# A change to a kernel

A Trainium2 kernel in Tile. Each change is traced through the code before it is run; then its result is given, and at the end why.

## The inputs

From the reference program:

~~~python
kernel_name = 'mk_adaln_d2_jaxref_r8_fb59f9'
~~~

The reference program's inputs, by name, type and shape:

~~~text
L0_attn_x: float32 [32, 256, 128]
L0_attn_w_dk: float32 [128, 128]
L0_attn_b_dk: float32 [128]
L0_attn_w_dv: float32 [128, 128]
L0_attn_b_dv: float32 [128]
L0_attn_w_uk: float32 [128, 128]
L0_attn_b_uk: float32 [128]
L0_attn_w_uv: float32 [128, 128]
L0_attn_b_uv: float32 [128]
L0_attn_w_o: float32 [128, 128]
L0_attn_b_o: float32 [128]
L0_ffn_gate_w: float32 [128, 8]
L0_ffn_w1: float32 [8, 128, 512]
L0_ffn_w2: float32 [8, 512, 128]
L0_ffn_w3: float32 [8, 128, 512]
L0_c: float32 [32, 128]
L0_wmod: float32 [128, 768]
L1_attn_in_proj_w: float32 [512, 128]
L1_attn_out_proj_w: float32 [128, 256]
L1_attn_conv_w_f: float32 [256, 4]
L1_attn_conv_b_f: float32 [256]
L1_attn_x_proj_w_f: float32 [40, 256]
L1_attn_dt_w_f: float32 [256, 8]
L1_attn_dt_b_f: float32 [256]
L1_attn_A_log_f: float32 [256, 16]
L1_attn_D_f: float32 [256]
L1_attn_conv_w_b: float32 [256, 4]
L1_attn_conv_b_b: float32 [256]
L1_attn_x_proj_w_b: float32 [40, 256]
L1_attn_dt_w_b: float32 [256, 8]
L1_attn_dt_b_b: float32 [256]
L1_attn_A_log_b: float32 [256, 16]
L1_attn_D_b: float32 [256]
L1_attn_ln1_g: float32 [128]
L1_attn_ln1_b: float32 [128]
L1_attn_ln_g: float32 [128]
L1_attn_ln_b: float32 [128]
L1_attn_kan_coef: float32 [2, 128, 128, 8]
L1_ffn_gate_w: float32 [128, 8]
L1_ffn_gate_b: float32 [8]
L1_ffn_w1: float32 [8, 128, 512]
L1_ffn_b1: float32 [8, 512]
L1_ffn_w2: float32 [8, 512, 128]
L1_ffn_b2: float32 [8, 128]
L1_c: float32 [32, 128]
L1_wmod: float32 [128, 768]
~~~

## The kernel

This version passes the check below. Parts that the changes do not touch are left out, as marked.

~~~python
import math
from contextlib import ExitStack
import numpy as np
import concourse.bacc as bacc
import concourse.bass as bass
import concourse.tile as tile
from concourse import mybir
from concourse.bass_utils import run_bass_kernel_spmd
from concourse.masks import make_identity, make_upper_triangular
F32 = mybir.dt.float32
U32 = mybir.dt.uint32
AF = mybir.ActivationFunctionType
ALU = mybir.AluOpType
AX = mybir.AxisListType
PSUM = bass.MemoryType.PSUM
DRAM = bass.MemoryType.DRAM
P = 128
D = 128
T = 256
H = 16
DH = 8
HP = 32
E = 8
FF = 512
NF = FF // P
CAP = 80
SLOTS = E * CAP
CH = 16
BLOCKS = 2 * CH + E - 1
ROW = 2 * FF + NF * D
DI = 256
# ... lines 32 to 50 stand in the diff
    COLS[_name] = (_at, _n)
NCOLS = sum(n for _, n in COLS.values())
def body(ctx: ExitStack, tc: tile.TileContext, a: dict, out: bass.AP):
    nc = tc.nc
    n_b = a["x"].shape[0]
    n_t = n_b * T // P
    n_p = n_b // 2
    def pool(stack, name, bufs=1, space=None):
        return stack.enter_context(tc.tile_pool(name=name, bufs=bufs, **({"space": space} if space else {})))
    const = pool(ctx, "const")
    res = pool(ctx, "res")
    scratch = pool(ctx, "scratch", space=DRAM)
    ident = const.tile([P, P], F32, tag="ident", name="ident")
    make_identity(nc, ident)
    mhalf = const.tile([P, 4], F32, tag="mhalf", name="mhalf")
    nc.gpsimd.memset(mhalf[:], -0.5)
    halfpi = const.tile([P, 1], F32, tag="halfpi", name="halfpi")
    nc.gpsimd.memset(halfpi[:], math.pi / 2)
    cols = const.tile([P, NCOLS], F32, tag="cols", name="cols")
    nc.sync.dma_start(cols[:], a["cols"])
    def col(name, i=0, n=1):
        at = COLS[name][0] + i
        return cols[:, at : at + n]
    iota_e = const.tile([P, E], F32, tag="iota_e", name="iota_e")
    nc.gpsimd.iota(iota_e[:], pattern=[[1, E]], base=0, channel_multiplier=0, allow_small_or_imprecise_dtypes=True)
    xs = []
    x_in = a["x"].rearrange("b (h p) d -> p (b h) d", p=P)
    for p in range(n_p):
        xt = res.tile([P, 4, D], F32, tag=f"x{p}", name=f"x{p}")
        nc.sync.dma_start(xt[:], x_in[:, 4 * p : 4 * p + 4, :])
        xs.append(xt)
    mods = []
    with ExitStack() as st:
        mp = pool(st, "modp", 2)
        mps = pool(st, "modps", 2, PSUM)
        for layer in range(2):
            wmod = mp.tile([P, MOD], F32, tag="wmod", name="wmod")
            nc.sync.dma_start(wmod[:], a[f"wmod{layer}"])
            cT = mp.tile([P, n_b], F32, tag="cT", name="cT")
            nc.sync.dma_start(cT[:], a[f"cT{layer}"])
            sc = mp.tile([P, n_b], F32, tag="sc", name="sc")
            nc.scalar.activation(sc[:], cT[:], AF.Silu)
            mod = mp.tile([n_b, MOD], F32, tag="mod", name="mod")
            for half in range(2):
                ps = mps.tile([n_b, MOD // 2], F32, tag="ps", name="ps")
                cut = slice(half * MOD // 2, (half + 1) * MOD // 2)
                nc.tensor.matmul(ps[:], sc[:], wmod[:, cut], start=True, stop=True)
                nc.vector.tensor_copy(mod[:, cut], ps[:])
            for which in (CA, CB):
                cut = mod[:, which * D : (which + 1) * D]
                nc.vector.tensor_scalar(cut, cut, 1.0, None, ALU.add)
            for which in (GA, GB):
                cut = mod[:, which * D : (which + 1) * D]
                sign = mp.tile([n_b, D], F32, tag="sign", name="sign")
                nc.vector.tensor_scalar(sign[:], cut, 0.0, 2.0, ALU.is_ge, ALU.mult)
                nc.vector.tensor_scalar(sign[:], sign[:], -1.0, None, ALU.add)
                size = mp.tile([n_b, D], F32, tag="size", name="size")
                nc.scalar.activation(size[:], cut, AF.Abs)
                nc.vector.tensor_scalar(size[:], size[:], 0.25, None, ALU.max)
                nc.vector.tensor_tensor(cut, sign[:], size[:], ALU.mult)
            mod_d = scratch.tile([n_b, MOD], F32, tag=f"mod{layer}", name=f"mod{layer}")
            nc.sync.dma_start(mod_d[:], mod[:])
            mods.append(mod_d)
    def norm(sp, to, src, eps, n=4):
        st6 = sp.tile([P, n, 6], F32, tag="st6", name="st6")
        mv = sp.tile([P, n, 2], F32, tag="mv", name="mv")
        for t in range(n):
            nc.vector.bn_stats(st6[:, t, :], src[:, t, :])
            nc.vector.bn_aggr(mv[:, t, :], st6[:, t, :])
        rstd = sp.tile([P, n], F32, tag="rstd", name="rstd")
        nc.vector.tensor_scalar(rstd[:], mv[:, :, 1], eps, None, ALU.add)
        nc.gpsimd.tensor_tensor(rstd[:], rstd[:], mhalf[:, :n], ALU.pow)
        for t in range(n):
            nc.vector.tensor_scalar(
                to[:, t, :], src[:, t, :], mv[:, t, 0:1], rstd[:, t : t + 1], ALU.subtract, ALU.mult
            )
    def per_row(mod, which, n):
        v = mod[:, :, which * D : (which + 1) * D]
        return v.unsqueeze(2).to_broadcast([P, n, 2, D])
    def tiles(t, n):
        return t.rearrange("p (b t) d -> p b t d", b=n)
    def transposed(ps, src, n):
        for t in range(n):
            nc.tensor.transpose(ps[:, t * P : (t + 1) * P], src[:, t, :], ident[:])
    with ExitStack() as st:
        wa = pool(st, "wa")
        pads = pool(st, "pads")
        sp = pool(st, "a_sp", 2)
        ap1 = pool(st, "a_1", 1)
        pp = pool(st, "a_p", 3)
        ps_s = pool(st, "a_pss", 3, PSUM)
        ps_m = pool(st, "a_psm", 2, PSUM)
# ... lines 143 to 145 left out
        rows = wa.tile([P, 3, D], F32, tag="rows", name="rows")
        nc.sync.dma_start(rows[:].rearrange("p a d -> p (a d)"), a["rows"].partition_broadcast(P))
# ... lines 148 to 152 left out
        for i in range(2):
# ... lines 154 to 158 left out
            padded.append(three)
        cosB = cosT[:].unsqueeze(2).to_broadcast([P, 4, H, DH])
# ... lines 161 to 172 left out
        def heads_transposed(to, pad, bb):
            ps = ps_s.tile([P, 2, 2 * T], F32, tag="s", name="s")
            for g in range(4):
                for t in range(2):
                    src = pad[:, 2 * bb + t, 4 * g : 4 * g + 4, :]
                    at = (g % 2) * T + t * P
                    nc.tensor.transpose(ps[:, g // 2, at : at + P], src.rearrange("p h d -> p (h d)"), ident[:])
            nc.scalar.copy(to[:].rearrange("p g t -> p (g t)"), ps[:].rearrange("p i t -> p (i t)"))
        def prepared(p):
            q_pad, k_pad, v_pad = padded[p % 2]
            mod = sp.tile([P, 2, 3 * D], F32, tag="mod", name="mod")
# ... lines 184 to 232 left out
        def maxima(b):
            bb = b % 2
            q_pad, k_pad, _ = padded[b // 2 % 2]
            kT = sp.tile([P, 4, T], F32, tag="kT", name="kT")
# ... lines 237 to 240 left out
            for g in range(4):
                for jp in range(2):
                    sc = unit(jp, g, qT, kT)
                    at = 4 * g + 2 * jp
# ... lines 245 to 256 left out
        def attended(b):
            p, bb = divmod(b, 2)
            kT, qmT = scored.pop(b)
            v_pad = padded[p % 2][2]
            x = xs[p][:, 2 * bb : 2 * bb + 2, :]
            oT = sp.tile([P, 4, T], F32, tag="oT", name="oT")
# ... lines 263 to 315 left out
        ready, scored = {}, {}
        def together(*work):
            work = [w for w in work if w is not None]
            while work:
                work = [w for w in work if next(w, work) is not work]
        together(prepared(0))
        ahead = None
        together(maxima(0))
        for b in range(n_b):
            p, bb = divmod(b, 2)
            if bb == 0:
                ahead = prepared(p + 1) if p + 1 < n_p else None
# ... lines 328 to 337 left out
    def first_max(pl, v, n=n_t):
# ... lines 339 to 342 left out
        at = wide(pl, n)
# ... lines 344 to 355 left out
        ps = ps_m.tile([P, 512], F32, tag="m", name="m")[:, : n * E]
# ... lines 357 to 373 left out
        ps = ps_m.tile([P, 512], F32, tag="m", name="m")[:, : n * E]
# ... lines 375 to 377 left out
    with ExitStack() as st:
        wb = pool(st, "wb")
        sp = pool(st, "b_sp", 2)
# ... lines 381 to 385 left out
        ps_m = pool(st, "b_psm", 2, PSUM)
# ... lines 387 to 399 left out
        for k in range(n_c):
# ... lines 401 to 405 left out
            rows_out.append(scratch.tile([BLOCKS * P, D], F32, tag=f"out{k}", name=f"out{k}"))
        def routed(k):
            lg = lgp.tile([P, CH, E], F32, tag="lg", name="lg")
            hs = []
            for i in range(CH // 4):
                p = k * CH // 4 + i
                mod = sp.tile([P, 2, 2 * D], F32, tag="mod", name="mod")
# ... lines 413 to 431 left out
            mag = wide(rt, CH)
# ... lines 433 to 471 left out
            at = wide(rt, CH)
            nc.vector.tensor_tensor(
                at[:], before[:].rearrange("p e t -> p t e"), within.rearrange("p (t e) -> p t e", e=E), ALU.add
            )
            rows_at = []
            for hot_i in (hot1, hot2):
                nc.vector.tensor_tensor(hot_i[:], hot_i[:], at[:], ALU.mult)
                row = thin(rt, CH)
                nc.vector.tensor_reduce(row[:], hot_i[:], AX.X, ALU.add)
                kk = f"row{next(names)}"
                row_u = rt.tile([P, CH], U32, tag=kk, name=kk)
                nc.vector.tensor_copy(row_u[:], row[:])
                rows_at.append(row_u)
            kk = f"past{next(names)}"
            past = rt.tile([P, BLOCKS, E], F32, tag=kk, name=kk)
            nc.vector.tensor_tensor(
                past[:],
                iota_k[:].unsqueeze(2).to_broadcast([P, BLOCKS, E]),
                upto[:].unsqueeze(1).to_broadcast([P, BLOCKS, E]),
                ALU.is_ge,
            )
            of = thin(rt, BLOCKS)
            nc.vector.tensor_reduce(of[:], past[:], AX.X, ALU.add)
            nc.vector.tensor_scalar(of[:], of[:], float(E - 1), float(P), ALU.min, ALU.mult)
            nc.vector.tensor_scalar(of[:], of[:], iota_p[:], None, ALU.add)
            kk = f"of{next(names)}"
            of_u = rt.tile([P, BLOCKS], U32, tag=kk, name=kk)
            nc.vector.tensor_copy(of_u[:], of[:])
            for t in range(CH):
                for row_u in rows_at:
                    nc.gpsimd.indirect_dma_start(
                        out=rows_in[k][:],
                        out_offset=bass.IndirectOffsetOnAxis(ap=row_u[:, t : t + 1], axis=0),
                        in_=hs[t // 4][:, t % 4, :],
# ... lines 506 to 508 left out
        def experts(k, of_u):
            for j in range(BLOCKS):
                w = actp.tile([P, ROW], F32, tag="w", name="w")
                nc.gpsimd.indirect_dma_start(
# ... lines 513 to 515 left out
                    in_offset=bass.IndirectOffsetOnAxis(ap=of_u[:, j : j + 1], axis=0),
                )
                h = actp.tile([P, D], F32, tag="hb", name="hb", bufs=4)
                nc.sync.dma_start(h[:], rows_in[k][j * P : (j + 1) * P, :])
                ps = ps_m.tile([P, 512], F32, tag="m", name="m")
                nc.tensor.transpose(ps[:, :P], h[:], ident[:])
# ... lines 522 to 525 left out
                for i, to in enumerate((pa, pb)):
                    for c in range(NF):
                        at = i * FF + c * P
                        nc.tensor.matmul(to[:, c, :], w[:, at : at + P], hT[:], start=True, stop=True)
                s = actp.tile([P, NF, P], F32, tag="s", name="s")
                nc.scalar.activation(s[:], pa[:], AF.Silu)
# ... lines 532 to 534 left out
                for c in range(NF):
                    at = 2 * FF + c * D
                    nc.tensor.matmul(po[:, :D], g[:, c, :], w[:, at : at + D], start=(c == 0), stop=(c == NF - 1))
                o = actp.tile([P, D], F32, tag="ob", name="ob")
                nc.scalar.copy(o[:], po[:, :D])
                nc.sync.dma_start(rows_out[k][j * P : (j + 1) * P, :], o[:])
        def combined(k, rows_at, mults):
            for i in range(CH // 4):
                p = k * CH // 4 + i
                mod = sp.tile([P, 2, D], F32, tag="gb", name="gb")
                for j in range(2):
                    nc.sync.dma_start(
                        mod[:, j, :], mods[0][2 * p + j, GB * D : (GB + 1) * D].partition_broadcast(P)
                    )
                acc = sp.tile([P, 4, D], F32, tag="acc", name="acc")
                for t in range(4):
                    at = slice(4 * i + t, 4 * i + t + 1)
                    for c in range(2):
                        got = gp.tile([P, D], F32, tag="got", name="got")
                        nc.gpsimd.indirect_dma_start(
# ... lines 555 to 557 left out
                            in_offset=bass.IndirectOffsetOnAxis(ap=rows_at[c][:, at], axis=0),
                        )
                        if c == 0:
                            nc.vector.tensor_scalar(acc[:, t, :], got[:], mults[c][:, at], None, ALU.mult)
                        else:
                            nc.vector.scalar_tensor_tensor(
                                acc[:, t, :], got[:], mults[c][:, at], acc[:, t, :], ALU.mult, ALU.add
                            )
                nc.vector.tensor_tensor(tiles(acc, 2), tiles(acc, 2), per_row(mod, 0, 2), ALU.mult)
                nc.vector.tensor_tensor(xs[p][:], xs[p][:], acc[:], ALU.add)
        ahead = routed(0)
        done = None
        for k in range(n_c):
            rows_at, mults, of_u = ahead
            if k + 1 < n_c:
                ahead = routed(k + 1)
            experts(k, of_u)
            if done is not None:
                combined(*done)
            done = k, rows_at, mults
        combined(*done)
    h2_d = [scratch.tile([P, 2, D], F32, tag=f"h2_{b}", name=f"h2_{b}") for b in range(n_b)]
    route = pool(ctx, "route")
    lg = route.tile([P, n_t, E], F32, tag="lg1", name="lg1")
    with ExitStack() as st:
# ... lines 583 to 783 stand in the diff
        sp = pool(st, "d_sp", 4)
        ps_m = pool(st, "d_psm", 2, PSUM)
        ps_d = pool(st, "d_psd", 1, PSUM)
        ps_h = pool(st, "d_psh", 2, PSUM)
        w1 = wd.tile([P, E, FF], F32, tag="w1", name="w1")
        nc.sync.dma_start(w1[:], a["w1_1"].rearrange("e d f -> d e f"))
        w2 = wd.tile([P, E, NF, D], F32, tag="w2", name="w2")
        nc.sync.dma_start(w2[:], a["w2_1"].rearrange("e (c f) d -> f e c d", f=P))
        b2 = wd.tile([P, E, D], F32, tag="b2", name="b2")
        nc.sync.dma_start(
            b2[:].rearrange("p e d -> p (e d)"), a["b2"].rearrange("e d -> (e d)").partition_broadcast(P)
        )
        gate_b = wd.tile([P, E], F32, tag="gate_b", name="gate_b")
        nc.sync.dma_start(gate_b[:], a["gate_b1"].partition_broadcast(P))
        iota_s = wd.tile([P, SLOTS], F32, tag="iota_s", name="iota_s")
# ... lines 799 to 802 left out
        nc.vector.tensor_tensor(pr[:], lg[:], gate_b[:].unsqueeze(1).to_broadcast([P, n_t, E]), ALU.add)
        top = thin(rt)
        nc.vector.tensor_reduce(top[:], pr[:], AX.X, ALU.max)
        nc.vector.tensor_tensor(pr[:], pr[:], over_e(top[:], n_t), ALU.subtract)
        nc.scalar.activation(pr[:], pr[:], AF.Exp)
# ... lines 808 to 812 left out
        run, _, ps = running(rt, ps_m, hot, n_t)
# ... lines 814 to 822 left out
        nc.vector.tensor_scalar(keep[:], pos[:], float(CAP), None, ALU.is_lt)
        nc.vector.tensor_tensor(cum[:], hot[:], iota_e[:].unsqueeze(1).to_broadcast([P, n_t, E]), ALU.mult)
        slot = thin(rt)
        nc.vector.tensor_reduce(slot[:], cum[:], AX.X, ALU.add)
        nc.vector.scalar_tensor_tensor(slot[:], slot[:], float(CAP), pos[:], ALU.mult, ALU.add)
        nc.vector.tensor_scalar(slot[:], slot[:], -float(SLOTS), None, ALU.add)
        nc.vector.tensor_tensor(slot[:], slot[:], keep[:], ALU.mult)
        nc.vector.tensor_scalar(slot[:], slot[:], float(SLOTS), None, ALU.add)
# ... lines 831 to 834 left out
        for b in range(n_b):
            h2 = sp.tile([P, 2, D], F32, tag="h2", name="h2")
            nc.sync.dma_start(h2[:], h2_d[b][:])
            for t in range(2):
# ... lines 839 to 841 left out
                for half, cut in ((0, slice(0, 512)), (1, slice(512, SLOTS))):
                    nc.tensor.matmul(
                        dp[:, half, : cut.stop - cut.start],
                        h2[:, t, :],
                        oh[:, cut],
# ... lines 847 to 856 left out
        for e in range(E):
            ph = ps_h.tile([P, NF, P], F32, tag="ph", name="ph")
            g = sp.tile([P, NF, CAP], F32, tag="g", name="g")
            for c in range(NF):
# ... lines 861 to 867 left out
                nc.scalar.activation(g[:, c, :], ph[:, c, :CAP], AF.Gelu_apprx_tanh, bias=col("b1", e * NF + c))
            po = ps_m.tile([P, 512], F32, tag="m", name="m")
# ... lines 870 to 875 left out
        for b in range(n_b):
            p, bb = divmod(b, 2)
            gb = sp.tile([P, D], F32, tag="gb", name="gb")
            nc.sync.dma_start(gb[:], mods[1][b, GB * D : (GB + 1) * D].partition_broadcast(P))
            y = sp.tile([P, 2, D], F32, tag="y", name="y")
            for t in range(2):
                i = 2 * b + t
                got = sp.tile([P, D], F32, tag="got", name="got")
                nc.gpsimd.indirect_dma_start(
# ... lines 885 to 887 left out
                    in_offset=bass.IndirectOffsetOnAxis(ap=idx[:, i : i + 1], axis=0),
                )
                nc.vector.scalar_tensor_tensor(y[:, t, :], got[:], gate[:, i : i + 1], gb[:], ALU.mult, ALU.mult)
            nc.vector.tensor_tensor(y[:], y[:], xs[p][:, 2 * bb : 2 * bb + 2, :], ALU.add)
            nc.sync.dma_start(out_t[:, 2 * b : 2 * b + 2, :], y[:])
def laid_out(v):
    def w(name):
        return np.asarray(v[name])
    def along(*arrays):
        return [np.ascontiguousarray(x.reshape(-1, P, *x.shape[1:]).swapaxes(0, 1)).reshape(P, -1) for x in arrays]
    both = ("f", "b")
    parts = {
        "b_dk": along(w("L0_attn_b_dk")),
        "b_dv": along(w("L0_attn_b_dv")),
        "ln1_g": along(w("L1_attn_ln1_g")),
        "ln1_b": along(w("L1_attn_ln1_b")),
        "ln_g": along(w("L1_attn_ln_g")),
# ... lines 905 to 911 stand in the diff
    )
    ang = np.arange(T, dtype=np.float32)[:, None] * inv[None, :]
    ang = np.concatenate([ang, ang], axis=-1).astype(np.float64)
    sign = np.where(np.arange(DH) < DH // 2, -1.0, 1.0)
    def table(x):
        x = x.astype(np.float32).reshape(T // P, P, DH).swapaxes(0, 1)
        return np.ascontiguousarray(np.concatenate([x, x], axis=1))
    arrays = {
        "x": w("L0_attn_x"),
        "cols": np.concatenate([c for n in COLS for c in parts[n]], axis=1),
        "rows": np.concatenate([w("L0_attn_b_uk"), w("L0_attn_b_uv"), w("L0_attn_b_o")]),
        "cos": table(np.cos(ang)),
        "sin": table(np.sin(ang) * sign),
        "gate_w0": w("L0_ffn_gate_w"),
        "moe0": np.concatenate(
            [
                w("L0_ffn_w1"),
                w("L0_ffn_w3"),
                w("L0_ffn_w2").reshape(E, NF, P, D).swapaxes(1, 2).reshape(E, P, NF * D),
# ... lines 931 to 940 stand in the diff
        "w1_1": w("L1_ffn_w1"),
        "w2_1": w("L1_ffn_w2"),
        "b2": w("L1_ffn_b2"),
    }
    for n in ("w_dk", "w_dv", "w_uk", "w_uv", "w_o"):
        arrays[n] = w(f"L0_attn_{n}")
    for layer in range(2):
        arrays[f"cT{layer}"] = w(f"L{layer}_c").T
        arrays[f"wmod{layer}"] = w(f"L{layer}_wmod")
    return {n: np.ascontiguousarray(x) for n, x in arrays.items()}
def program(arrays):
    nc = bacc.Bacc("TRN2", target_bir_lowering=False, num_devices=1)
    given = {
        n: nc.dram_tensor(f"in_{n}", x.shape, mybir.dt.from_np(x.dtype), kind="ExternalInput").ap()
# ... lines 955 to 965 left out
~~~

## The check

Each version is built for the chip and then run in the instruction-level simulator with its race detector on. The run must end, and the outputs must be finite and agree with the reference within bounds. A version can fail by a data race, a semaphore race, a deadlock, NaN or inf, wrong values, a read of memory that it has not written, or a refusal by the build. The simulator fills memory that was never written with NaN and refuses most reads of bytes that still belong to an earlier tile. Tile gives a tile its slot at its first write; tiles of one tag take their slots in the order in which the code first writes them, while other ready work may be reordered; a deadlock over slots is found when the kernel is built.

## Change 1, to the kernel above

~~~diff
--- before.py
+++ after.py
@@ -32,19 +32,21 @@
 NB = DI // P
 DS = 16
 DTR = 8
-XR = DTR + 2 * DS
 DC = 4
-SC = 8
+CG = P // DS
+RG = 32
+NQ = RG // CG
 GRID = 8
 MOD = 6 * D
 SA, CA, GA, SB, CB, GB = range(6)
 ROUND = 12582912.0
 BIG = 1.0e30
+MANUAL = {mybir.EngineType.PE, mybir.EngineType.Activation, mybir.EngineType.DVE, mybir.EngineType.Pool}
 TURN = 6.283185
 COLS = {}
 for _name, _n in (
     ("b_dk", 1), ("b_dv", 1),
-    ("conv_b", 2 * NB), ("dt_b", 2 * NB), ("D", 2 * NB), ("conv_w", 2 * NB * DC), ("A_log", 2 * NB * DS),
+    ("conv_b", 2 * NB), ("D", 2 * NB), ("A_log", 2 * NB * DS),
     ("ln1_g", 1), ("ln1_b", 1), ("ln_g", 1), ("ln_b", 1), ("b1", E * NF),
 ):
     _at = sum(n for _, n in COLS.values())
@@ -583,201 +585,387 @@
         wc = pool(st, "wc")
         sp = pool(st, "c_sp", 2)
         one = pool(st, "c_one", 1)
-        kp = pool(st, "c_kan", 2)
-        big = pool(st, "c_big", 2)
-        bcd = pool(st, "c_bcd", 4, DRAM)
-        ps_m = pool(st, "c_psm", 4, PSUM)
-        ps_y = pool(st, "c_psy", 4, PSUM)
+        big = pool(st, "c_big", 4)
+        ps_a = pool(st, "c_psa", 1, PSUM)
+        ps_u = pool(st, "c_psu", 2, PSUM)
+        ps_y = pool(st, "c_psy", 1, PSUM)
+        ps_m = pool(st, "c_psm", 1, PSUM)
+        y_bank = ps_y.tile([P, 2, T], F32, tag="y", name="y")
+        m_bank = ps_m.tile([P, 2, T], F32, tag="m", name="m")
+        turns = iter(range(10**6))
+        out_w = wc.tile([P, NB, D], F32, tag="out_w", name="out_w")
+        nc.sync.dma_start(out_w[:], a["out_wT"].rearrange("(n p) e -> p n e", p=P))
         in_w = wc.tile([P, 2 * DI], F32, tag="in_w", name="in_w")
         nc.sync.dma_start(in_w[:], a["in_wT"])
-        out_w = wc.tile([P, NB, D], F32, tag="out_w", name="out_w")
-        nc.sync.dma_start(out_w[:], a["out_wT"].rearrange("(n p) e -> p n e", p=P))
-        xp_w = wc.tile([P, 2, NB, XR], F32, tag="xp_w", name="xp_w")
-        dt_w = wc.tile([DTR, 2, DI], F32, tag="dt_w", name="dt_w")
+        taps = wc.tile([P, 2, NB, DC, P], F32, tag="taps", name="taps")
+        nc.sync.dma_start(taps[:].rearrange("p d n c k -> p (d n c k)"), a["conv_rows"].partition_broadcast(P))
         for d in range(2):
-            nc.sync.dma_start(xp_w[:, d], a["xp_wT"][d].rearrange("(n p) r -> p n r", p=P))
+            for n in range(NB):
+                nc.gpsimd.tensor_tensor(
+                    taps[:, d, n],
+                    taps[:, d, n],
+                    in_w[:, n * P : (n + 1) * P].unsqueeze(1).to_broadcast([P, DC, P]),
+                    ALU.mult,
+                )
+        xp_dt = wc.tile([P, 2, NB, DTR], F32, tag="xp_dt", name="xp_dt")
+        xp_bc = wc.tile([P, 2, NB, 2, P], F32, tag="xp_bc", name="xp_bc")
+        dt_w = wc.tile([DTR + 1, 2, DI], F32, tag="dt_w", name="dt_w")
+        for d in range(2):
+            nc.sync.dma_start(xp_dt[:, d], a["xp_dtT"][d].rearrange("(n p) r -> p n r", p=P))
+            nc.sync.dma_start(
+                xp_bc[:, d].rearrange("p n i r -> p n (i r)"), a["xp_bcT"][d].rearrange("(n p) r -> p n r", p=P)
+            )
             nc.sync.dma_start(dt_w[:, d], a["dt_wT"][d])
         coef = wc.tile([P, 2, GRID, D], F32, tag="coef", name="coef")
         for i in range(2):
             nc.sync.dma_start(coef[:, i], a["coefT"][i].rearrange("k i j -> i k j"))
         gate1 = wc.tile([P, E], F32, tag="gate1", name="gate1")
         nc.sync.dma_start(gate1[:], a["gate_w1"])
-        a_neg = wc.tile([P, 2 * NB * DS], F32, tag="a_neg", name="a_neg")
-        nc.scalar.activation(a_neg[:], col("A_log", 0, 2 * NB * DS), AF.Exp)
-        nc.vector.tensor_scalar(a_neg[:], a_neg[:], -1.0, None, ALU.mult)
+        spread = wc.tile([P, NQ, CG, DS], F32, tag="spread", name="spread")
+        nc.sync.dma_start(spread[:].rearrange("p q c s -> p (q c s)"), a["spread"])
+        gather = wc.tile([P, NQ, RG], F32, tag="gather", name="gather")
+        nc.sync.dma_start(gather[:].rearrange("p q c -> p (q c)"), a["gather"])
+        a_neg = wc.tile([P, 2 * NB, DS], F32, tag="a_neg", name="a_neg")
+        flat_a = a_neg[:].rearrange("p i s -> p (i s)")
+        nc.scalar.activation(flat_a, col("A_log", 0, 2 * NB * DS), AF.Exp)
+        nc.vector.tensor_scalar(flat_a, flat_a, -1.0, None, ALU.mult)
+        spread_a = wc.tile([P, 2 * NB, NQ, CG, DS], F32, tag="spread_a", name="spread_a")
+        skip = wc.tile([P, 2 * NB, P], F32, tag="skip", name="skip")
+        for i in range(2 * NB):
+            nc.vector.tensor_tensor(
+                spread_a[:, i].rearrange("p q c s -> p (q c) s"),
+                spread[:].rearrange("p q c s -> p (q c) s"),
+                a_neg[:, i, :].unsqueeze(1).to_broadcast([P, NQ * CG, DS]),
+                ALU.mult,
+            )
+            nc.vector.tensor_scalar(skip[:, i, :], ident[:], col("D", i), None, ALU.mult)
+        das = []
+        for d in range(2):
+            das.append([wc.tile([P, 2, 2, T], F32, tag=f"da{d}{i}", name=f"da{d}{i}") for i in range(3)])
+            for t in das[d]:
+                edge = 0 if d == 0 else T - 1
+                nc.gpsimd.memset(t[:, :, :, edge : edge + 1], 0.0)
+        xds = [wc.tile([DTR + 1, 2, T], F32, tag=f"xd{i}", name=f"xd{i}") for i in range(2)]
+        for t in xds:
+            nc.gpsimd.memset(t[:], 1.0)
         turn = wc.tile([P, 2], F32, tag="turn", name="turn")
         nc.vector.tensor_scalar(turn[:, 0:1], col("ln_g"), 1.0 / (2 * math.pi), None, ALU.mult)
         nc.vector.tensor_scalar(turn[:, 1:2], col("ln_b"), 1.0 / (2 * math.pi), None, ALU.mult)
-        taps = wc.tile([P, 2 * NB * DC, P], F32, tag="taps", name="taps")
-        for i in range(2 * NB * DC):
-            nc.vector.tensor_scalar(taps[:, i, :], ident[:], col("conv_w", i), None, ALU.mult)
-        def mod_of(mod, which):
-            return mod[:, which * D : (which + 1) * D].unsqueeze(1).to_broadcast([P, 2, D])
+        def half_bank():
+            return m_bank[:, next(turns) % 2, :]
+        def vector_of(mod, i):
+            return mod[:, i * D : (i + 1) * D].unsqueeze(1).to_broadcast([P, 2, D])
+        def row_of(b):
+            return xs[b // 2][:, 2 * (b % 2) : 2 * (b % 2) + 2, :]
+        def moments(src, eps):
+            st6 = sp.tile([P, 2, 6], F32, tag="st6", name="st6", bufs=3)
+            mv = sp.tile([P, 2, 2], F32, tag="mv", name="mv", bufs=3)
+            for t in range(2):
+                nc.vector.bn_stats(st6[:, t, :], src[:, t, :])
+            for t in range(2):
+                nc.vector.bn_aggr(mv[:, t, :], st6[:, t, :])
+            rstd = sp.tile([P, 2], F32, tag="rstd", name="rstd", bufs=3)
+            nc.vector.tensor_scalar(rstd[:], mv[:, :, 1], eps, None, ALU.add)
+            nc.gpsimd.tensor_tensor(rstd[:], rstd[:], mhalf[:, :2], ALU.pow)
+            return mv, rstd
+        def normed(to, src, mv, rstd):
+            for t in range(2):
+                nc.vector.tensor_scalar(
+                    to[:, t, :], src[:, t, :], mv[:, t, 0:1], rstd[:, t : t + 1], ALU.subtract, ALU.mult
+                )
+        ready = {}
         def front(b):
-            p, bb = divmod(b, 2)
-            x = xs[p][:, 2 * bb : 2 * bb + 2, :]
-            mod = sp.tile([P, MOD], F32, tag="mod", name="mod")
-            nc.sync.dma_start(mod[:], mods[1][b].partition_broadcast(P))
-            h = sp.tile([P, 2, D], F32, tag="h", name="h")
-            norm(sp, h, x, 1e-5, 2)
-            nc.vector.tensor_tensor(h[:], h[:], mod_of(mod, CA), ALU.mult)
-            nc.vector.tensor_tensor(h[:], h[:], mod_of(mod, SA), ALU.add)
+            x = row_of(b)
+            mod = sp.tile([P, 2 * D], F32, tag="mod_a", name="mod_a")
+            nc.sync.dma_start(mod[:], mods[1][b, 0 : 2 * D].partition_broadcast(P))
+            yield "A"
+            h = sp.tile([P, 2, D], F32, tag="h", name="h", bufs=4)
+            mv, rstd = moments(x, 1e-5)
+            yield "A"
+            normed(h, x, mv, rstd)
+            nc.gpsimd.tensor_tensor(h[:], h[:], vector_of(mod, CA), ALU.mult)
+            nc.gpsimd.tensor_tensor(h[:], h[:], vector_of(mod, SA), ALU.add)
+            yield "A"
+            mv, rstd = moments(h, 1e-12)
+            yield "A"
             o = sp.tile([P, 2, D], F32, tag="o", name="o")
-            norm(sp, o, h, 1e-12, 2)
-            ps = ps_m.tile([P, 512], F32, tag="m", name="m")
+            normed(o, h, mv, rstd)
+            yield "A"
+            ps = half_bank()
             transposed(ps, o, 2)
             oT = sp.tile([P, T], F32, tag="oT", name="oT")
-            nc.vector.tensor_scalar(oT[:], ps[:, :T], col("ln1_g"), col("ln1_b"), ALU.mult, ALU.add)
-            xp = one.tile([P, NB, T], F32, tag="xp", name="xp")
+            nc.scalar.activation(oT[:], ps[:], AF.Identity, scale=col("ln1_g"), bias=col("ln1_b"))
+            yield "B"
             sz = sp.tile([P, NB, T], F32, tag="sz", name="sz")
-            for zi in range(2):
-                ps = ps_m.tile([P, 512], F32, tag="m", name="m")
-                for n in range(NB):
-                    at = (zi * NB + n) * P
-                    nc.tensor.matmul(ps[:, n * T : (n + 1) * T], in_w[:, at : at + P], oT[:], start=True, stop=True)
-                both = ps[:].rearrange("p (n t) -> p n t", n=NB)
-                if zi == 0:
-                    nc.vector.tensor_copy(xp[:], both)
-                else:
-                    nc.scalar.activation(sz[:], both, AF.Silu)
+            for n in range(NB):
+                ps = half_bank()
+                at = DI + n * P
+                nc.tensor.matmul(ps[:], in_w[:, at : at + P], oT[:], start=True, stop=True)
+                nc.scalar.activation(sz[:, n, :], ps[:], AF.Silu)
             xc = sp.tile([P, 2, NB, T], F32, tag="xc", name="xc")
             for d in range(2):
                 for n in range(NB):
-                    i = d * NB + n
-                    ps = ps_m.tile([P, 512], F32, tag="m", name="m")
+                    ps = half_bank()
                     for c in range(DC - 1, -1, -1):
                         s = DC - 1 - c
                         to = ps[:, s:T] if d == 0 else ps[:, 0 : T - s]
-                        of = xp[:, n, 0 : T - s] if d == 0 else xp[:, n, s:T]
-                        nc.tensor.matmul(to, taps[:, i * DC + c, :], of, start=(s == 0), stop=(c == 0))
-                    nc.scalar.activation(xc[:, d, n, :], ps[:, :T], AF.Silu, bias=col("conv_b", i))
-            dt = sp.tile([P, 2, NB, T], F32, tag="dt", name="dt")
-            sf = one.tile([P, 2, NB, T], F32, tag="sf", name="sf")
-            bcs = []
+                        of = oT[:, 0 : T - s] if d == 0 else oT[:, s:T]
+                        nc.tensor.matmul(
+                            to, taps[:, d, n, c, :], of, start=(s == 0), stop=(c == 0), skip_group_check=True
+                        )
+                    nc.scalar.activation(xc[:, d, n, :], ps[:], AF.Silu, bias=col("conv_b", d * NB + n))
+                yield "A"
+            bc = sp.tile([P, 2, 2, T], F32, tag="bc", name="bc")
             for d in range(2):
-                ps = ps_m.tile([P, 512], F32, tag="m", name="m")
+                for i in range(2):
+                    ps = half_bank()
+                    for n in range(NB):
+                        nc.tensor.matmul(
+                            ps[:],
+                            xp_bc[:, d, n, i, :],
+                            xc[:, d, n, :],
+                            start=(n == 0),
+                            stop=(n == NB - 1),
+                            skip_group_check=True,
+                        )
+                    nc.scalar.copy(bc[:, d, i, :], ps[:])
+                yield "A"
+            xd = xds[b % 2]
+            for d in range(2):
+                ps = half_bank()
                 for n in range(NB):
                     nc.tensor.matmul(
-                        ps[:XR, :T], xp_w[:, d, n, :], xc[:, d, n, :], start=(n == 0), stop=(n == NB - 1)
+                        ps[:DTR, :],
+                        xp_dt[:, d, n, :],
+                        xc[:, d, n, :],
+                        start=(n == 0),
+                        stop=(n == NB - 1),
+                        skip_group_check=True,
                     )
-                xd = sp.tile([XR, T], F32, tag=f"xd{d}", name=f"xd{d}")
-                nc.vector.tensor_copy(xd[:], ps[:XR, :T])
-                bc = bcd.tile([2 * DS, T], F32, tag="bc", name="bc")
-                nc.sync.dma_start(bc[:], xd[DTR:XR, :])
-                bcs.append(bc)
+                nc.scalar.copy(xd[0:DTR, d, :], ps[:DTR, :])
+            yield "A"
+            dt = sp.tile([P, 2, NB, T], F32, tag="dt", name="dt")
+            u = sp.tile([P, 2, NB, T], F32, tag="u", name="u")
+            for d in range(2):
                 for n in range(NB):
-                    i = d * NB + n
-                    ps = ps_m.tile([P, 512], F32, tag="m", name="m")
+                    ps = half_bank()
+                    nc.tensor.matmul(ps[:], dt_w[:, d, n * P : (n + 1) * P], xd[:, d, :], start=True, stop=True)
+                    nc.scalar.activation(u[:, d, n, :], ps[:], AF.Abs)
+                    nc.scalar.activation(dt[:, d, n, :], ps[:], AF.Relu)
+                yield "A"
+            nc.scalar.activation(u[:], u[:], AF.Exp, scale=-1.0)
+            nc.scalar.activation(u[:], u[:], AF.Ln, bias=1.0)
+            yield "A"
+            nc.gpsimd.tensor_tensor(dt[:], dt[:], u[:], ALU.add)
+            yield "A"
+            nc.gpsimd.tensor_tensor(u[:], dt[:], xc[:], ALU.mult)
+            ready[b] = h, sz, xc, dt, u, bc
+        def back(b, h, ys):
+            x = row_of(b)
+            mod = sp.tile([P, 3 * D], F32, tag="mod_b", name="mod_b")
+            nc.sync.dma_start(mod[:], mods[1][b, GA * D : (CB + 1) * D].partition_broadcast(P))
+            ps = half_bank()
+            for t in range(2):
+                for i in range(2 * NB):
                     nc.tensor.matmul(
-                        ps[:, :T], dt_w[:, d, n * P : (n + 1) * P], xd[0:DTR, :], start=True, stop=True
+                        ps[:, t * D : (t + 1) * D],
+                        ys[:, i // NB, i % NB, t * P : (t + 1) * P],
+                        out_w[:, i % NB, :],
+                        start=(i == 0),
+                        stop=(i == 2 * NB - 1),
+                        skip_group_check=True,
                     )
-                    nc.scalar.activation(sf[:, d, n, :], ps[:, :T], AF.Abs, bias=col("dt_b", i))
-                    nc.vector.tensor_scalar(dt[:, d, n, :], ps[:, :T], col("dt_b", i), 0.0, ALU.add, ALU.max)
-            nc.scalar.activation(sf[:], sf[:], AF.Exp, scale=-1.0)
-            nc.scalar.activation(sf[:], sf[:], AF.Ln, bias=1.0)
-            nc.vector.tensor_tensor(dt[:], dt[:], sf[:], ALU.add)
-            u = sp.tile([P, 2, NB, T], F32, tag="u", name="u")
-            nc.vector.tensor_tensor(u[:], dt[:], xc[:], ALU.mult)
-            return x, mod, h, sz, xc, dt, u, bcs
-        def back(b, x, mod, h, sz, xc, dt, u, bcs):
-            ys = one.tile([P, 2, NB, T], F32, tag="ys", name="ys")
-            for d in range(2):
-                edge = 0 if d == 0 else T - 1
-                inner = slice(1, T) if d == 0 else slice(0, T - 1)
-                step = 1 if d == 0 else -1
-                py = [ps_y.tile([P, T], F32, tag="y", name="y") for _ in range(NB)]
-                for k in range(DS // SC):
-                    bt = big.tile([P, SC, T], F32, tag="bt", name="bt")
-                    ct = big.tile([P, SC, T], F32, tag="ct", name="ct")
-                    for t, at in ((bt, k * SC), (ct, DS + k * SC)):
-                        src = bcs[d][at : at + SC, :].rearrange("s t -> (s t)")
-                        nc.sync.dma_start(t[:].rearrange("p s t -> p (s t)"), src.partition_broadcast(P))
-                    for n in range(NB):
-                        i = d * NB + n
-                        da = big.tile([P, SC, T], F32, tag="da", name="da")
-                        nc.gpsimd.memset(da[:, :, edge : edge + 1], 0.0)
-                        for s in range(SC):
-                            at = i * DS + k * SC + s
-                            nc.scalar.activation(
-                                da[:, s, inner], dt[:, d, n, inner], AF.Exp, scale=a_neg[:, at : at + 1]
-                            )
-                        hs = big.tile([P, SC, T], F32, tag="hs", name="hs")
-                        nc.vector.tensor_tensor(
-                            hs[:], u[:, d, n, :].unsqueeze(1).to_broadcast([P, SC, T]), bt[:], ALU.mult
-                        )
-                        flat = hs[:].rearrange("p s t -> p (s t)")[:, ::step]
-                        nc.vector.tensor_tensor_scan(
-                            flat, da[:].rearrange("p s t -> p (s t)")[:, ::step], flat, 0.0, ALU.mult, ALU.add
-                        )
-                        nc.vector.tensor_tensor(hs[:], hs[:], ct[:], ALU.mult)
-                        for s in range(SC):
-                            at = k * SC + s
-                            nc.tensor.matmul(py[n][:], ident[:], hs[:, s, :], start=(at == 0), stop=(at == DS - 1))
-                for n in range(NB):
-                    nc.vector.scalar_tensor_tensor(
-                        ys[:, d, n, :], xc[:, d, n, :], col("D", d * NB + n), py[n][:], ALU.mult, ALU.add
-                    )
-                nc.vector.tensor_tensor(ys[:, d], ys[:, d], sz[:], ALU.mult)
-            ps = ps_m.tile([P, 512], F32, tag="m", name="m")
-            for t in range(2):
-                for d in range(2):
-                    for n in range(NB):
-                        i = d * NB + n
-                        nc.tensor.matmul(
-                            ps[:, t * D : (t + 1) * D],
-                            ys[:, d, n, t * P : (t + 1) * P],
-                            out_w[:, n, :],
-                            start=(i == 0),
-                            stop=(i == 2 * NB - 1),
-                        )
-            om = sp.tile([P, 2, D], F32, tag="om", name="om")
-            nc.scalar.copy(om[:].rearrange("p t d -> p (t d)"), ps[:, : 2 * D])
-            norm(sp, om, om, 1e-12, 2)
-            ps = ps_m.tile([P, 512], F32, tag="m", name="m")
+            om = one.tile([P, 2, D], F32, tag="om", name="om")
+            nc.scalar.copy(om[:].rearrange("p t d -> p (t d)"), ps[:])
+            yield "B"
+            mv, rstd = moments(om, 1e-12)
+            yield "B"
+            normed(om, om, mv, rstd)
+            yield "B"
+            ps = half_bank()
             transposed(ps, om, 2)
             w = one.tile([P, T], F32, tag="w", name="w")
-            nc.vector.tensor_scalar(w[:], ps[:, :T], turn[:, 0:1], turn[:, 1:2], ALU.mult, ALU.add)
-            kan = ps_m.tile([P, 512], F32, tag="m", name="m")
-            for k in range(1, GRID + 1):
-                r = kp.tile([P, T], F32, tag="r", name="r")
-                nc.vector.tensor_scalar(r[:], w[:], float(k), ROUND, ALU.mult, ALU.add)
-                nc.vector.tensor_scalar(r[:], r[:], -ROUND, None, ALU.add)
-                nc.vector.scalar_tensor_tensor(r[:], w[:], float(k), r[:], ALU.mult, ALU.subtract)
-                m = kp.tile([P, T], F32, tag="mag", name="mag")
-                nc.scalar.activation(m[:], r[:], AF.Abs)
-                sn = kp.tile([P, T], F32, tag="sn", name="sn")
-                nc.scalar.activation(sn[:], r[:], AF.Sin, scale=TURN)
-                cs = kp.tile([P, T], F32, tag="cs", name="cs")
-                nc.scalar.activation(cs[:], m[:], AF.Sin, scale=-TURN, bias=halfpi[:])
-                nc.tensor.matmul(kan[:, :T], coef[:, 0, k - 1, :], cs[:], start=(k == 1), stop=False)
-                nc.tensor.matmul(kan[:, :T], coef[:, 1, k - 1, :], sn[:], start=False, stop=(k == GRID))
-            kT = one.tile([P, 2, P], F32, tag="kT", name="kT")
-            nc.scalar.copy(kT[:].rearrange("p t d -> p (t d)"), kan[:, :T])
-            ps = ps_m.tile([P, 512], F32, tag="m", name="m")
-            transposed(ps, kT, 2)
-            nc.vector.tensor_tensor(h[:], h[:], ps[:, :T].rearrange("p (t d) -> p t d", t=2), ALU.add)
-            nc.vector.tensor_tensor(h[:], h[:], mod_of(mod, GA), ALU.mult)
-            nc.vector.tensor_tensor(x, x, h[:], ALU.add)
+            nc.scalar.activation(w[:], ps[:], AF.Identity, scale=turn[:, 0:1], bias=turn[:, 1:2])
+            yield "B"
+            r = one.tile([P, GRID, T], F32, tag="r", name="r")
+            m = one.tile([P, GRID, T], F32, tag="mag", name="mag")
+            halves = [slice(i * GRID // 2, (i + 1) * GRID // 2) for i in range(2)]
+            for cut in halves:
+                for i in range(cut.start, cut.stop):
+                    nc.scalar.mul(r[:, i, :], w[:], float(i + 1))
+                yield "B"
+                nc.vector.tensor_scalar(m[:, cut], r[:, cut], ROUND, -ROUND, ALU.add, ALU.add)
+            for cut in halves:
+                nc.vector.tensor_tensor(r[:, cut], r[:, cut], m[:, cut], ALU.subtract)
+                nc.scalar.activation(m[:, cut], r[:, cut], AF.Abs)
+                yield "B"
+            for cut in halves:
+                nc.scalar.activation(r[:, cut], r[:, cut], AF.Sin, scale=TURN)
+                nc.scalar.activation(m[:, cut], m[:, cut], AF.Sin, scale=-TURN, bias=halfpi[:])
+            yield "B"
+            for cut in halves:
+                ps = half_bank()
+                for t in range(2):
+                    for i in range(cut.start, cut.stop):
+                        for j, of in enumerate((m, r)):
+                            nc.tensor.matmul(
+                                ps[:, t * D : (t + 1) * D],
+                                of[:, i, t * P : (t + 1) * P],
+                                coef[:, j, i, :],
+                                start=(i == cut.start and j == 0),
+                                stop=(i == cut.stop - 1 and j == 1),
+                                skip_group_check=True,
+                            )
+                nc.vector.tensor_tensor(h[:], h[:], ps[:].rearrange("p (t d) -> p t d", t=2), ALU.add)
+                yield "B"
+            nc.gpsimd.tensor_tensor(h[:], h[:], vector_of(mod, 0), ALU.mult)
+            nc.gpsimd.tensor_tensor(x, x, h[:], ALU.add)
+            yield "B"
+            mv, rstd = moments(x, 1e-5)
+            yield "B"
             h2 = sp.tile([P, 2, D], F32, tag="h2", name="h2")
-            norm(sp, h2, x, 1e-5, 2)
-            nc.vector.tensor_tensor(h2[:], h2[:], mod_of(mod, CB), ALU.mult)
-            nc.vector.tensor_tensor(h2[:], h2[:], mod_of(mod, SB), ALU.add)
+            normed(h2, x, mv, rstd)
+            nc.gpsimd.tensor_tensor(h2[:], h2[:], vector_of(mod, CB - GA), ALU.mult)
+            nc.gpsimd.tensor_tensor(h2[:], h2[:], vector_of(mod, SB - GA), ALU.add)
             nc.sync.dma_start(h2_d[b][:], h2[:])
-            ps = ps_m.tile([P, 512], F32, tag="m", name="m")
+            yield "B"
+            ps = half_bank()
             transposed(ps, h2, 2)
             h2T = one.tile([P, T], F32, tag="h2T", name="h2T")
-            nc.scalar.copy(h2T[:], ps[:, :T])
-            ps = ps_m.tile([P, 512], F32, tag="m", name="m")
+            nc.scalar.copy(h2T[:], ps[:])
+            yield "B"
+            ps = half_bank()
             for t in range(2):
                 nc.tensor.matmul(
                     ps[:, t * E : (t + 1) * E], h2T[:, t * P : (t + 1) * P], gate1[:], start=True, stop=True
                 )
             nc.vector.tensor_copy(lg[:, 2 * b : 2 * b + 2, :].rearrange("p t e -> p (t e)"), ps[:, : 2 * E])
-        ready = front(0)
-        for b in range(n_b):
-            ahead = front(b + 1) if b + 1 < n_b else None
-            back(b, *ready)
-            ready = ahead
+        UNITS = 2 * NB * 2 * 2
+        PER_Y = UNITS // (2 * NB)
+        n_u = n_b * UNITS
+        class Unit:
+            def __init__(self, k):
+                self.b, i = divmod(k, UNITS)
+                self.k = k
+                self.d, self.n = i // (NB * PER_Y), i // PER_Y % NB
+                qs, rows = divmod(i % PER_Y, 2)
+                self.groups = [(j, 2 * rows + j, p, 2 * qs + p) for p in range(2) for j in range(2)]
+            def spreads(self, to, w, of):
+                d, n = self.d, self.n
+                for j, r, p, q in self.groups:
+                    of_r = slice(r * RG, (r + 1) * RG)
+                    yield to[:, j, p, :], w[of_r, q].rearrange("p c s -> p (c s)"), of[of_r, d, n, :]
+        live = {}
+        sums = {}
+        def spread_out(k_a, k_u):
+            work = []
+            if 0 <= k_a < n_u:
+                e = live[k_a] = Unit(k_a)
+                arg = ps_a.tile([P, 2, 2, T], F32, tag="arg", name="arg")
+                work.append(list(e.spreads(arg, spread_a[:, e.d * NB + e.n], ready[e.b][3])))
+            if 0 <= k_u < n_u:
+                v = live[k_u]
+                v.ub = ps_u.tile([P, 2, 2, T], F32, tag="ub", name="ub")
+                work.append(list(v.spreads(v.ub, spread, ready[v.b][4])))
+            for i in range(4):
+                for of in work:
+                    to, lhs, rhs = of[i]
+                    nc.tensor.matmul(to, lhs, rhs, start=True, stop=True)
+            if 0 <= k_a < n_u:
+                e.da = das[e.d][k_a % 3]
+                inner = slice(1, T) if e.d == 0 else slice(0, T - 1)
+                nc.scalar.activation(
+                    e.da[:].rearrange("p i j t -> p (i j) t")[:, :, inner],
+                    arg[:].rearrange("p i j t -> p (i j) t")[:, :, inner],
+                    AF.Exp,
+                )
+        def by_b(k):
+            e = live[k]
+            by_four = e.ub[:].rearrange("p i j t -> p (i j) t")
+            b_of = ready[e.b][5][:, e.d, 0, :].unsqueeze(1).to_broadcast([P, 4, T])
+            nc.vector.tensor_tensor(by_four, by_four, b_of, ALU.mult)
+        def scanned(k):
+            e = live[k]
+            step = 1 if e.d == 0 else -1
+            e.hs = big.tile([P, 4, T], F32, tag="hs", name="hs")
+            nc.vector.tensor_tensor_scan(
+                e.hs[:].rearrange("p g t -> p (g t)")[:, ::step],
+                e.da[:].rearrange("p i j t -> p (i j t)")[:, ::step],
+                e.ub[:].rearrange("p i j t -> p (i j t)")[:, ::step],
+                0.0,
+                ALU.mult,
+                ALU.add,
+            )
+        def by_c(k):
+            e = live[k]
+            c_of = ready[e.b][5][:, e.d, 1, :].unsqueeze(1).to_broadcast([P, 4, T])
+            nc.gpsimd.tensor_tensor(e.hs[:], e.hs[:], c_of, ALU.mult)
+        def gathered(k):
+            pair = [live.pop(k), live.pop(k + 1)]
+            e = pair[0]
+            if k % PER_Y == 0:
+                y = sums[k // PER_Y] = y_bank[:, k // PER_Y % 2, :]
+                nc.tensor.matmul(
+                    y[:],
+                    skip[:, e.d * NB + e.n, :],
+                    ready[e.b][2][:, e.d, e.n, :],
+                    start=True,
+                    stop=False,
+                    skip_group_check=True,
+                )
+            y = sums[k // PER_Y]
+            for i in range(4):
+                for of in pair:
+                    j, r, p, q = of.groups[i]
+                    nc.tensor.matmul(
+                        y[r * RG : (r + 1) * RG, :],
+                        gather[:, q, :],
+                        of.hs[:, 2 * j + p, :],
+                        start=False,
+                        stop=(q == NQ - 1),
+                        skip_group_check=True,
+                    )
+        gated = {}
+        def gate_y(i):
+            b, at = divmod(i, 2 * NB)
+            if at == 0:
+                gated[b] = one.tile([P, 2, NB, T], F32, tag="ys", name="ys")
+            d, n = divmod(at, NB)
+            nc.vector.tensor_tensor(gated[b][:, d, n, :], sums.pop(i)[:], ready[b][1][:, n, :], ALU.mult)
+            if at == 2 * NB - 1:
+                streams.append(waiting(back(b, ready.pop(b)[0], gated.pop(b)), "B"))
+        def waiting(stream, phase):
+            return [stream, phase]
+        streams = []
+        def advance(phase):
+            for s in list(streams):
+                if s[1] == phase:
+                    s[1] = next(s[0], None)
+                    if s[1] is None:
+                        streams.remove(s)
+        with tc.manual_schedule(engines=MANUAL):
+            for _ in front(0):
+                pass
+            started = 1
+            for g in range(-2, n_u + UNITS + 8):
+                while started < n_b and g >= UNITS * (started - 1) - 6:
+                    streams.append(waiting(front(started), "A"))
+                    started += 1
+                advance("A")
+                spread_out(g + 2, g + 1)
+                if 0 <= g < n_u:
+                    scanned(g)
+                if 0 <= g + 1 < n_u:
+                    by_b(g + 1)
+                if 0 <= g < n_u:
+                    by_c(g)
+                advance("B")
+                if g % 2 == 1 and 0 <= g - 3 < n_u:
+                    gathered(g - 3)
+                if g % 4 == 2 and 0 <= g - 6 < n_u:
+                    gate_y((g - 6) // PER_Y)
+                if g >= n_u and not streams and g > n_u + 8:
+                    break
     with ExitStack() as st:
         wd = pool(st, "wd")
         rt = pool(st, "d_rt")
@@ -905,7 +1093,7 @@
         "ln_b": along(w("L1_attn_ln_b")),
         "b1": along(*w("L1_ffn_b1")),
     }
-    for n in ("conv_b", "dt_b", "D", "conv_w", "A_log"):
+    for n in ("conv_b", "D", "A_log"):
         parts[n] = along(*(w(f"L1_attn_{n}_{d}") for d in both))
     inv = (np.float32(1.0) / np.float32(10000.0) ** (np.arange(0, DH, 2, dtype=np.float32) / np.float32(DH))).astype(
         np.float32
@@ -931,10 +1119,28 @@
             ],
             axis=2,
         ).reshape(E * P, ROW),
+        "conv_rows": np.concatenate(
+            [np.ascontiguousarray(w(f"L1_attn_conv_w_{d}").reshape(NB, P, DC).swapaxes(1, 2)).reshape(-1) for d in both]
+        ),
         "in_wT": w("L1_attn_in_proj_w").T,
         "out_wT": w("L1_attn_out_proj_w").T,
-        "xp_wT": np.stack([w(f"L1_attn_x_proj_w_{d}").T for d in both]),
-        "dt_wT": np.stack([w(f"L1_attn_dt_w_{d}").T for d in both]),
+        "xp_dtT": np.stack([w(f"L1_attn_x_proj_w_{d}")[:DTR].T for d in both]),
+        "xp_bcT": np.stack(
+            [
+                np.concatenate(
+                    [np.tile(w(f"L1_attn_x_proj_w_{d}")[DTR + i * DS : DTR + (i + 1) * DS].T, (1, CG)) for i in range(2)],
+                    axis=1,
+                )
+                for d in both
+            ]
+        ),
+        "dt_wT": np.stack(
+            [np.concatenate([w(f"L1_attn_dt_w_{d}").T, w(f"L1_attn_dt_b_{d}")[None, :]]) for d in both]
+        ),
+        "spread": np.repeat(np.tile(np.eye(RG, dtype=np.float32), (P // RG, 1)), DS, axis=1),
+        "gather": np.ascontiguousarray(
+            np.repeat(np.eye(RG, dtype=np.float32), DS, axis=0).reshape(NQ, P, RG).swapaxes(0, 1)
+        ).reshape(P, NQ * RG),
         "coefT": w("L1_attn_kan_coef").transpose(0, 3, 2, 1),
         "gate_w1": w("L1_ffn_gate_w"),
         "gate_b1": w("L1_ffn_gate_b"),
~~~

### Trace

1. Hunks in diff order.
- Constants: `XR`, `SC` go. `CG = P // DS` = 8, `RG = 32`, `NQ` = 4 and `MANUAL` (PE, Activation, DVE, Pool) arrive. `COLS` loses `dt_b` and `conv_w`.
- Pools: `c_sp` 2, `c_one` 1, `c_big` 4; PSUM `c_psa` 1, `c_psu` 2, `c_psy` 1, `c_psm` 1.
- Weights: `taps`, `xp_dt`, `xp_bc`, `dt_w` (9 rows), `spread`, `gather`, `spread_a`, `skip`, six `da` tiles, two `xd` tiles.
- `front` and `back` become generators that yield phase "A" or "B".
- The scan is cut into `Unit`s: `spread_out`, `by_b`, `scanned`, `by_c`, `gathered`, `gate_y`.
- A driver loop over `g` runs inside `tc.manual_schedule(engines=MANUAL)`.
- Host arrays: `conv_rows`, `xp_dtT`, `xp_bcT`, `dt_wT` with a bias row, `spread`, `gather`.

2. PSUM space. `arg` is 2·2·256·4 = 4096 bytes, two banks. `ub` is two banks with two slots, so four. `y_bank` and `m_bank` are 2048 bytes each. The total is 2+4+1+1 = 8 banks, which fits exactly. SBUF: `wc` about 66 KiB, `sp` about 51, `one` about 23, `big` 16, near 156 KiB before `res`; `res` adds 32 KiB at `n_b` = 32, and the sum stays under the limit.

3. Do two row tiles write one bank? `groups` holds `(j, 2 * rows + j, p, 2 * qs + p)` and the output is `to[:, j, p, :]`. Each `j` is one 2 KiB bank, and within a unit `j` fixes `r`, so one bank meets one row tile. The next unit's `arg` takes the single slot only after the `Exp` read. This closes.

4. Index maps. `spread` column is ch·16+s with ch = q·8+c, and row p carries ch = p%32, so the output partition is c·16+s. `xp_bcT` tiles the 16 B rows 8 times, giving the same order. `gather[p, q, c]` is 1 where q·8+p//16 = c. The four units of one (d, n) cover r = 0..3 by q = 0..3 once each. `taps` is conv weight times `in_w` column, and since the projection has no bias, zero padding carries over. `xds` are set to 1.0 and only rows 0..7 are overwritten, so row 8 multiplies the bias row. These maps agree.

5. Does a `start=True` in `y_bank` damage an open group? Group i takes gathers at g = 4i+3 and 4i+5; group i+1 opens at g = 4i+7. The Trainium skill's PSUM page says `first_mm` clears bits over the bank, not data, so a finished half keeps its sum. `m_bank` groups each finish within one segment. This closes too.

6. Engine legality. `by_b` has one PSUM input and writes fp32 to PSUM on VectorE; the scan has one PSUM input. `by_c` and the other GpSimd operations name SBUF tiles only.

7. Short-lived rings. `da` for unit k is written at trip k-2, read at k and rewritten for k+3 at k+1. `ub` for g+1 reuses the slot of g-1, scanned one trip before. `hs` for g+1 at even g+1 reuses the slot of g-3, gathered at g. All three release points come before the reuse.

8. Time of `front`. From the appended trip, one "A" segment runs per trip: the mod load, `moments(x)`, `normed` with CA/SA, `moments(h)`, `normed(o)`, then the transpose, which yields "B" in the sixth trip. The later `advance("B")` of that same trip runs the `sz` activations and the d = 0 conv. The rest ends in trip 15. `front(1)` starts at g = -2 and ends at g = 12; it is needed by `spread_out` for k_a = 16 at g = 14. Data are ready in time.

9. Is a ring of two deep enough for `sz` and `xc`? `sz = sp.tile(` carries no `bufs`, so the pool's 2 applies. `front(2)` starts when `g >= UNITS * (started - 1) - 6` = 10. Its segments: g = 10 mod, 11 moments, 12 normed, 13 moments, 14 `o`, 15 transpose; then at g = 15, phase "B", `nc.scalar.activation(sz[:, n, :], ps[:], AF.Silu)`. This is the third `sz`, so it needs the slot of `sz` of batch 0.

10. Last read of batch 0's `sz`: `sums.pop(i)[:], ready[b][1][:, n, :]` in `gate_y(3)`. It runs when `g % 4 == 2` and (g-6)//4 = 3, which is g = 18. So the first write of the third `sz` stands three trips before the read that frees its slot. Likewise the third `xc` is written in that "B" at g = 15, while `gathered(12)`, which reads batch 0's `xc` in the `skip` matmul, stands after `advance("B")` in the same trip.

11. Can `gate_y(3)` run while ScalarE waits? It needs `gathered(14)`, issued on TensorE at g = 17. Before it on TensorE stand the conv matmuls of g = 15 into `half_bank()`. Two `sz` matmuls take both halves, so the first conv matmul reuses a half that the blocked `Silu` has yet to read. TensorE therefore stops, and `gathered(12)` and `gathered(14)` stand behind it. The cycle is: `Silu` to slot of `sz(0)` to `gate_y(3)` to `gathered(14)` to conv matmul to `Silu`.

12. A second route closes the same ring. On VectorE, `scanned(18)` precedes `gate_y(3)` in trip 18 and needs the `Exp` for unit 18, issued on ScalarE at g = 16 behind the blocked `Silu`.

13. Could reordering save it? Ordinarily ready work could pass the stuck write, but all four engines in the ring are listed in `MANUAL`, and the name and use point to the code's order being kept on them. The manager's body is not printed. Does a third batch exist? `CH = 16` tiles of 128 rows is 8 batches per chunk, and `routed(0)` always runs, visiting `p = k * CH // 4 + i` for i = 0..3 and indexing `xs[p]` in `combined`, so `n_b` is at least 8.

14. Other tags of batch 2: `bc`, first written at g = 16 (trip 7 being conv d = 1 at g = 16, `bc` at g = 17), has batch 0's last read in `by_c(15)` at g = 15, so it is free. `u` and `dt` come later still. `h` has four slots. Only `sz` and `xc` are short.

15. Weighing. Index maps, banks and engine rules hold. The one fault is the two-deep `sz`/`xc` ring against a `front` that starts six units early; with fixed engine order the cycle is met on every schedule, at batch 2. The forecast is a deadlock over slots, expected when the kernel is built. The remaining doubt is how strictly the manual schedule holds the order.

Verdict before the run: it deadlocks (chance of passing: 10 in 100).

### Result

The version deadlocked.

~~~text
DeadlockException: Deadlock detected!
Tile mod_b_16797 (needed by I-16798, InstDMACopy from kernel.py::766) is waiting for a slot of tag 'mod_b' (without tag= or offset=, a tile's tag is its name) of pool 'c_sp' (bufs=2); all of that tag's slots are held by mod_b_15771, mod_b_16284.
Tile mod_a_16982 (needed by I-16983, InstDMACopy from kernel.py::680) is waiting for a slot of tag 'mod_a' (without tag= or offset=, a tile's tag is its name) of pool 'c_sp' (bufs=2); all of that tag's slots are held by mod_a_15956, mod_a_16469.
Tile sz_15648 (needed by I-15650, InstActivation from kernel.py::704) is waiting for a slot of tag 'sz' (without tag= or offset=, a tile's tag is its name) of pool 'c_sp' (bufs=2); all of that tag's slots are held by sz_15145, sz_15318.
Tile hs_15694 (needed by I-15695, InstTensorScalarPtr from kernel.py::891) is waiting for a slot of tag 'hs' (without tag= or offset=, a tile's tag is its name) of pool 'c_big' (bufs=4); all of that tag's slots are held by hs_15574, hs_15598, hs_15624, hs_15644.
If the tiles on a line above must be live at the same time, raise bufs= for their tag or give some of them another tag.
  line 1169, in kernel: nc = program(arrays)
  line 1164, in program: with tile.TileContext(nc) as tc, ExitStack() as ctx:
~~~

## Trying a fix

Steps 9 to 11 found it. `sz_15648` is the third `sz`, written at g = 15; `sz_15145` and `sz_15318` are batches 0 and 1. `hs_15694` waits behind it for `gathered(12)`. A later `front` puts `sz` and `xc` after their releases, without extra SBUF.

~~~diff
--- before.py
+++ after.py
@@ -949,5 +949,5 @@
             started = 1
             for g in range(-2, n_u + UNITS + 8):
-                while started < n_b and g >= UNITS * (started - 1) - 6:
+                while started < n_b and g >= UNITS * (started - 1) - 2:
                     streams.append(waiting(front(started), "A"))
                     started += 1
~~~

`front(2)` now starts at g = 14 and first writes the third `sz` and `xc` at g = 19, after `gate_y(3)` at 18 and `gathered(12)` at 15. It fills `ready[2]` at g = 28, before `spread_out` needs it at 30; later batches shift by 16. `front(1)` already starts at -2. No tile grows, so the main risk is a race or wrong value that the deadlock hid. Chance of passing: 86 in 100.

The patched version passed the check.

The run confirms that the later start removes the deadlock and hides no second fault the check sees; the patched version was not run on a chip. The patch cures the fault. It gives up four trips of `front`'s lead over the scan and keeps the rest of the change. `bufs=3` on both `sz` and `xc` would keep that lead, but no run tested it or its SBUF cost.

## Why change 1 failed

A slot is free only after its tile's last use. Where engines keep the code's order, neither that use nor any work it waits for may depend on, or stand in an engine's order behind, the write that takes the slot. Here `gate_y(3)` needed `gathered(14)`, which stood on TensorE behind matmuls that waited for the blocked `Silu`; the message and the code bear this out. That `MANUAL` keeps the order is likely, since its body is not printed. Before the change, `front(b + 1)` stood whole before `back(b)`, so the third `sz` and `xc` came after `back(0)`.

On a chip. The build stops while the instructions are being ordered, so no program exists and nothing reaches a chip.

The trace in hindsight. Steps 9 to 11 decided it, and their trip counts recount correctly. Two statements are false. Step 14: "`bc`, first written at g = 16"; the first `bc` of batch 2 is written at g = 17, as its own bracket says, and the conclusion about `bc` stands. Step 13: "all four engines in the ring"; the ring runs through ScalarE, VectorE and TensorE, and GpSimd, though listed in `MANUAL`, has no part in it.

Step 12's route through `scanned(18)` is a real dependency, but the message shows VectorE stopped sooner, likely at unit 16's scan for want of an `hs` slot. Step 13 also guessed that `MANUAL` fixes the code's order; the result supports this for those three engines. The second short tag that the trace named, `xc`, is not in the message, likely because its write stands behind the blocked `sz`. In the patched version both tags' third tiles come after their releases.

To carry over. Where a hand-ordered schedule starts the next batch early, compute for each two-slot tag the trip of the third tile's first write and the trip of the first tile's last use. If the use stands later, follow what it waits for, engine by engine: the order deadlocks when that chain leads back to the blocked write, and otherwise the write only waits.
